# A change to a kernel

A Trainium2 kernel in raw Bass for eight cores. Each change is traced through the code before it is run; then its result is given, and at the end why.

## The inputs

From the reference program:

~~~python
kernel_name = 'mk_adj_preln_d4_adj_r2_3b94be'
~~~

The reference program's inputs, by name, type and shape, before any split over the cores:

~~~text
x: float32 [8, 1024, 128]
adj: int32 [1024, 1024]
L0_gnn_Ws: float32 [128, 64]
L0_gnn_Wt: float32 [128, 64]
L0_gnn_Wc: float32 [128, 128]
L1_gnn_Wq: float32 [128, 128]
L1_gnn_Wk: float32 [128, 128]
L1_gnn_Wv: float32 [128, 128]
L1_gnn_Wo: float32 [128, 128]
L1_gnn_bo: float32 [128]
L2_gnn_W: float32 [128, 128]
L2_gnn_a: float32 [256, 1]
L2_gnn_node_weights: float32 [1024]
L2_gnn_node_bias: float32 [1024]
L2_gnn_ln_gamma: float32 [128]
L2_gnn_ln_beta: float32 [128]
L3_gnn_W: float32 [128, 128]
L3_gnn_a: float32 [256, 1]
~~~

## The kernel

This version passes the check below. Parts that the changes do not touch are left out, as marked.

~~~python
from contextlib import ExitStack
import numpy as np
import concourse.bass as bass
from concourse import mybir
from concourse.alu_op_type import AluOpType as ALU
ACT = mybir.ActivationFunctionType
F32, F16, BF16, I32 = mybir.dt.float32, mybir.dt.float16, mybir.dt.bfloat16, mybir.dt.int32
CORES = 8
P = 128
N = 1024
D = 128
T = N // P
HT = T // 2
HALF = N // 2
HEADS = 4
DH = D // HEADS
DK = 64
BIG = 1.0e30
EPS = 1e-5
ALPHA = 0.2
SPLIT = 64.0
VSCALE = 256.0
SHIFT = 1024.0
PBIAS = float(8 * np.log(2.0))
WK = 3
S2_BANK = 3
ACC_BANK = 5
ACC1_BANK = 7
SPARE_BANK = 5
VW = D + 1
LAG = 3
S1_RATE = 2.5
S1_LEAD = 2.0
WARM_UP = 56
PLACES = 6
DVE_LOW0 = (0, 2, 3, 5, 6)
ALL_DVE1 = 24
AW = 2 * (DH + 1)
ACT_ROWS = ((2, 0),)
DVE_MASK = ((2, 7), (3, 7), (3, 10), (3, 13), (3, 15))
S1_ROW0, S1_ROW1 = DK, 3 * DH
L1_BEFORE = ((3, ("LN", 1, 0)), (6, ("NR", 1, 0)))
L2_BEFORE = ((4, ("OT", 0)), (5, ("WO", 0)), (6, ("LN", 2, 0)), (8, ("NR", 2, 0)), (9, ("T", 2, 0)),
             (10, ("V", 2, 0), ("SC", 2, 0)), (11, ("LN2", 0)), (15, ("SV", 2, 0)), (16, ("SB", 2, 0)))
def make_schedule():
    sched = []
    def put(*items):
        sched.extend(items)
    def s1(layer, u, t, *key_halves):
        return [("S1", layer, u, t, kh) for kh in key_halves]
    put(("LN", 0, 0), ("LN", 0, 1), ("NR", 0, 0), ("T", 0, 0), ("QK", 0, 0, 0), ("QK", 0, 1, 0))
    put(("NR", 0, 1), ("MASK", 0), ("SET1",), ("QL", 0, 0, 0), ("T", 0, 1), ("TURN", 0), ("QK", 0, 1, 1), ("MASK", 1))
    put(*s1(0, 0, 0, 0), ("MASK", 2), *s1(0, 0, 1, 0), ("TURN", 1), *s1(0, 0, 2, 0), ("TURN", 2), ("MASK", 3))
    put(*s1(0, 0, 3, 0), ("TURN", 3), *s1(0, 0, 0, 1), *s1(0, 0, 1, 1), *s1(0, 0, 2, 1), ("V", 0, 0), *s1(0, 0, 3, 1))
    put(("QK", 0, 0, 1), ("QL", 0, 1, 0), ("WARM", 2, 7), ("M", 0, 0), ("QL", 0, 1, 1), ("VL", 0, 0), ("WARM", 4, 7))
    put(("QL", 0, 0, 1))
    put(("MASK", HT))
    steps = 2 * T
    beside = {s: [] for s in range(steps + LAG)}
    beside[1] += [("V", 0, 1), ("VL", 0, 1)]
    for i in range(HT):
        beside[2 * i] += s1(0, 1, i, 0, 1)
        beside[2 * i] += [("MASK", HT + i + 1)] if i + 1 < HT else []
        beside[2 * i + 1] += [("TURN", HT + i)]
    beside[T - 1] += [("M", 0, 1), ("FOLD",)]
    beside[3] += [("CONST1",)]
    beside[T + 1] += [("FOLD2",)]
    for later, *items in L1_BEFORE:
        beside[T + later] += items
    for s in range(steps + LAG):
        if s < steps:
            put(("S2", 0, s), ("EXP", 0, s))
        put(*beside[s])
        if 1 <= s <= steps:
            put(("LO", 0, s - 1))
# ... lines 76 to 85 left out
    put(("SHIFT",), ("BIAS", 1))
    waiting = [x for kh in range(2) for t in range(HT) for x in s1(1, 1, t, kh)]
    for u in range(2, 2 * HEADS):
        scores = [x for kh in range(2) for t in range(HT) for x in s1(1, u, t, kh)]
        waiting += scores[0:1] + [("M", 1, u - 1)] + scores[1:]
    waiting += [("M", 1, 2 * HEADS - 1)]
    steps = HT * 2 * HEADS
    half = steps // 2
    beside = {s: [] for s in range(steps + LAG)}
# ... lines 95 to 98 left out
    for s in range(steps + LAG):
# ... lines 100 to 102 left out
        rows = []
        while waiting and (owed >= 1 or waiting[0][0] == "M"):
            item = waiting.pop(0)
            if item[0] == "M":
# ... lines 107 to 131 left out
        beside = {s: [] for s in range(steps + LAG)}
# ... lines 133 to 151 left out
SCHEDULE = make_schedule()
ON_WORK_BANKS = ("FOLD", "T", "QK", "V", "TURN", "S1", "M", "OT", "WO", "SB", "SA", "SC", "FOLD2")
WORK = [item for item in SCHEDULE if item[0] in ON_WORK_BANKS]
def nth(*item):
    return [x for x in SCHEDULE if x[0] == item[0]].index(item) + 1
HELD_BANK = {("QK", 0, 1, 0): 3, ("QK", 0, 1, 1): 4, ("T", 1, 0): 5, ("T", 1, 1): 3, ("QK", 1, 1, 1): 4, ("V", 1, 0): 6,
             ("V", 1, 1): 5, ("QK", 1, 0, 1): 7, ("V", 0, 0): 5, ("QK", 0, 0, 1): 6,
             ("SB", 2, 0): 4, ("SB", 2, 1): 7, ("SB", 3, 0): 4, ("SB", 3, 1): 7}
ROTATED = [item for item in WORK if item not in HELD_BANK]
def use_no(*item):
    return WORK.index(item)
def low_cols(layer, s, vector):
    if layer == 0:
        return slice(0, HALF) if (s % 8 in DVE_LOW0 or s == 2 * T - 1) == vector else None
    return slice(0, 2 * HALF) if (s >= ALL_DVE1) == vector else None
LOWS = [item for item in SCHEDULE if item[0] == "LO"]
def nth_low(layer, s, vector):
    return sum(low_cols(*x[1:], vector) is not None for x in LOWS[:LOWS.index(("LO", layer, s)) + 1])
MASKED = [item for item in SCHEDULE if item[0] == "ZM"]
def nth_masked(layer, s):
    same = [x for x in MASKED if (x[1:] in DVE_MASK) == ((layer, s) in DVE_MASK)]
    return same.index(("ZM", layer, s)) + 1
def acc_place(hf, n):
    if n < 3:
        return (ACC_BANK if hf == 0 else ACC_BANK + 2), n * VW
    return ACC_BANK + 1, hf * VW
def tiles_of(hf):
    return slice(hf * HT, (hf + 1) * HT)
def cols_of(hf):
    return slice(hf * HALF, (hf + 1) * HALF)
def tile_cols(t):
    return slice(t * P, (t + 1) * P)
def build(nc, x, adj, w, out):
    with ExitStack() as ctx:
        def sb(name, shape, dt=F32):
            return ctx.enter_context(nc.sbuf_tensor(name, shape, dt))
        def sem(name):
            return ctx.enter_context(nc.semaphore(name))
        x_sb = sb("x_sb", [P, T, D])
        adj_sb = sb("adj_sb", [P, T, N], I32)
        mask_a = sb("mask_a", [P, T, N], BF16)
# ... lines 193 to 212 left out
        q_b, k_b = sb("q_b", [DK + 1, N], F16), sb("k_b", [DK + 1, N], F16)
# ... lines 214 to 219 left out
        st_k = [sb(f"st_k{h}", [S1_ROW1 + 1, N], F16) for h in range(HEADS)]
# ... lines 221 to 244 left out
        def later(k, blocks=1):
            return adj_sb[:, k:k + blocks].bitcast(F32).rearrange("p a (b c) -> p (a b) c", c=HALF)
# ... lines 247 to 249 left out
        bank = ctx.enter_context(nc.psum_tensor("bank", [P, 8, HALF], F32))
# ... lines 251 to 253 left out
        adj_in = [sem(f"adj_in{k}") for k in range(T)]
        out_done = sem("out_done")
        idents, blank, rows_set = sem("idents"), sem("blank"), sem("rows_set")
        consts = sem("consts")
        folded, shift_ready = sem("folded"), sem("shift_ready")
        stat_s, var_ready, eps_s, rstd_ready, ln_ready = (
            sem("stat_s"), sem("var_ready"), sem("eps_s"), sem("rstd_ready"), sem("ln_ready"))
        stat2_s, var2_ready, eps2_s, rstd2_ready, offset_ready, n2_ready, scaled_s, v2_ready = (
            sem("stat2_s"), sem("var2_ready"), sem("eps2_s"), sem("rstd2_ready"), sem("offset_ready"), sem("n2_ready"),
            sem("scaled_s"), sem("v2_ready"))
        wk_full = sem("wk_full")
        h_ready = sem("h_ready")
        hi_ready, qk_ready, v_hi, v_lo = sem("hi_ready"), sem("qk_ready"), sem("v_hi"), sem("v_lo")
        raw_ready, v3_ready = sem("raw_ready"), sem("v3_ready")
        st_in = [[[sem(f"st_{name}{h}_{hf}") for hf in range(2)] for h in range(HEADS)] for name in "qk"]
        masked, turned_out = sem("masked"), sem("turned_out")
        s1_done, m_row = sem("s1_done"), sem("m_row")
        s2_full, exp_done = sem("s2_full"), sem("exp_done")
        lo_dve, lo_pool, av_done = sem("lo_dve"), sem("lo_pool"), sem("av_done")
        rec_s, x_out = sem("rec_s"), sem("x_out")
        rec1_s, o_ready, ot_ready, bias_in, wo_out = (
            sem("rec1_s"), sem("o_ready"), sem("ot_ready"), sem("bias_in"), sem("wo_out"))
        gate_s = sem("gate_s")
        sc_read, sv_s, sv_ready = sem("sc_read"), sem("sv_s"), sem("sv_ready")
        sc_ready = sem("sc_ready")
        g_done, c_s, c_ready, cb_full, d_ready = sem("g_done"), sem("c_s"), sem("c_ready"), sem("cb_full"), sem("d_ready")
        z_done, zm_dve, zm_pool, p_done = sem("z_done"), sem("zm_dve"), sem("zm_pool"), sem("p_done")
        hp_s, pos_s, neg_s, elu_ready = sem("hp_s"), sem("pos_s"), sem("neg_s"), sem("elu_ready")
        def wait_rows(eng, layer, hf):
            if layer == 0:
                eng.wait_ge(x_in[hf], 16)
            elif layer == 2:
                eng.wait_ge(wo_out, nth("WO", hf))
            else:
                eng.wait_ge(x_out, {1: 0, 3: 2}[layer] + hf + 1)
        def wait_released(eng, kind, *at):
            if kind == "T":
                eng.wait_ge(h_ready, nth(kind, *at))
            elif kind == "QK":
                eng.wait_ge(qk_ready, nth("QL", *at))
            elif kind == "V" and at[0] < 2:
                eng.wait_ge(v_lo, nth("VL", *at))
            elif kind == "V" and at[0] == 2:
                eng.wait_ge(raw_ready, at[1] + 1)
            elif kind == "V":
                eng.wait_ge(v3_ready, at[1] + 1)
            elif kind == "TURN":
                eng.wait_ge(turned_out, nth(kind, *at))
            elif kind == "S1":
                eng.wait_ge(s1_done, nth(kind, *at))
            elif kind == "M":
                eng.wait_ge(m_row, nth(kind, *at))
            elif kind == "OT":
                eng.wait_ge(ot_ready, nth(kind, *at))
            elif kind == "WO":
                eng.wait_ge(wo_out, nth(kind, *at))
            elif kind == "SA":
                eng.wait_ge(d_ready, nth("SA", *at))
            elif kind == "SC":
                eng.wait_ge(sc_read, nth(kind, *at))
            elif kind == "FOLD":
                eng.wait_ge(folded, 1)
            elif kind == "FOLD2":
                eng.wait_ge(folded, 2)
        def work_bank(*item):
            return bank[:, HELD_BANK[item] if item in HELD_BANK else ROTATED.index(item) % WK]
        def wait_low(eng, layer, s):
            if low_cols(layer, s, True):
                eng.wait_ge(lo_dve, nth_low(layer, s, True))
            if low_cols(layer, s, False):
                eng.wait_ge(lo_pool, nth_low(layer, s, False))
        def wait_masked(eng, layer, s):
            eng.wait_ge(zm_dve if (layer, s) in DVE_MASK else zm_pool, nth_masked(layer, s))
        def previous(kind, layer, s, places):
            steps = [item for item in SCHEDULE if item[0] == kind and (item[1] < 2) == (layer < 2)]
            n = steps.index((kind, layer, s)) - places
            return steps[n][1:] if n >= 0 else None
        def place(layer, s, places):
            return ((2 * T if layer % 2 else 0) + s) % places
        def s2_bank(layer, s):
            return bank[:, S2_BANK + s % 2] if layer == 0 else \
                bank[:, S2_BANK + s % 2 * 2:S2_BANK + s % 2 * 2 + 2]
# ... lines 336 to 349 left out
            def stack(i, hf, h):
                sp.wait_ge(qk_ready, nth("QL", 1, i, hf))
                high, low, dst = high1[i], low1[i], (st_q, st_k)[i]
                rows = slice(h * DH, (h + 1) * DH)
                for n, src in enumerate((high, high, low) if i == 0 else (high, low, high)):
                    sp.dma_start(dst[h][n * DH:(n + 1) * DH, cols_of(hf)], src[rows, cols_of(hf)])\
                        .then_inc(st_in[i][h][hf], 16)
            def store(hf):
                sp.wait_ge(x_out, 5 + hf)
                sp.dma_start(out.rearrange("(t p) d -> p t d", p=P)[:, tiles_of(hf)], x_sb[:, tiles_of(hf)])\
                    .then_inc(out_done, 16)
# ... lines 361 to 375 left out
        def _(pe):
            def take(*item):
                if item not in HELD_BANK:
                    n = ROTATED.index(item)
                    if n >= WK:
                        wait_released(pe, *ROTATED[n - WK])
                return work_bank(*item)
            def transpose_rows(layer, hf):
                bk = take("T", layer, hf)
                for n in range(HT):
                    pe.wait_ge(ln_ready, HT * (nth("NR", layer, hf) - 1) + n + 1)
                    last = pe.transpose(bk[:, tile_cols(n)], hn[:, hf * HT + n], ident_f[:])
                last.then_inc(wk_full, 1)
            def project_qk(layer, i, hf):
                bk = take("QK", layer, i, hf)
                if layer == 0:
                    pe.wait_ge(w0_in[("q0", "k0")[i]], 16)
                else:
                    pe.wait_ge(w_in[1], 16 * 5)
                pe.wait_ge(h_ready, nth("T", layer, hf))
                weight = w_sb[("q", "k")[i] + str(layer)]
                pe.matmul(bk, weight[:], h_t[:, cols_of(hf)], start=True, stop=True).then_inc(wk_full, 1)
            def project_v(layer, hf):
                bk = take("V", layer, hf)
                if layer == 0:
                    pe.wait_ge(w0_in["v0"], 16)
                elif layer == 1:
                    pe.wait_ge(consts, 1)
                    pe.wait_ge(x_out, nth("OUT", 0, 1))
                pe.wait_ge(h_ready, nth("T", layer, hf))
                for n in range(HT):
                    last = pe.matmul(bk[:, tile_cols(n)], h_t[:, tile_cols(hf * HT + n)], w_sb[f"v{layer}"][:],
                                     start=(n == 0), stop=(n == HT - 1), skip_group_check=True)
                last.then_inc(wk_full, 1)
            def turn_mask(k):
                bk = take("TURN", k).bitcast(BF16)
                pe.wait_ge(masked, k + 1)
                for t in range(T):
                    last = pe.transpose(bk[:, tile_cols(t)], mask_a[:, k, tile_cols(t)], ident_b[:])
                last.then_inc(wk_full, 1)
            def query_scores(layer, u, t, kh):
                bk = take("S1", layer, u, t, kh)
                if layer == 0:
                    pe.wait_ge(qk_ready, nth("QL", 0, 0, u))
                    pe.wait_ge(hi_ready, nth("QK", 0, 1, kh))
                    pe.matmul(bk, q_a[:, tile_cols(u * HT + t)], k_a[:, cols_of(kh)], start=True, stop=True)\
                        .then_inc(wk_full, 1)
                else:
                    hf, h = divmod(u, HEADS)
                    if u < 3:
                        pe.wait_ge(hi_ready, max(nth("QK", 1, 0, hf), nth("QK", 1, 1, kh)))
                        rows = slice(h * DH, (h + 1) * DH)
                        q, k = high1[0][rows], high1[1][rows]
                    else:
                        pe.wait_ge(st_in[0][h][hf], 3 * 16)
                        pe.wait_ge(st_in[1][h][kh], 3 * 16)
                        q, k = st_q[h][0:S1_ROW1], st_k[h][0:S1_ROW1]
                    pe.matmul(bk, q[:, tile_cols(hf * HT + t)], k[:, cols_of(kh)], start=True, stop=True)\
                        .then_inc(wk_full, 1)
            def maxima_row(layer, u):
                bk = take("M", layer, u)
                row = S1_ROW0 if layer == 0 else S1_ROW1
                pe.wait_ge(s1_done, max(nth("S1", layer, u, t, 1) for t in range(HT)))
                for n in range(HT):
                    last = pe.matmul(bk[row:row + 1, tile_cols(n)], mx[:, layer, u, n:n + 1], ident_h[:], start=(n == 0),
                                     stop=(n == HT - 1), skip_group_check=True)
                last.then_inc(wk_full, 1)
            def key_scores(layer, s):
                dst = s2_bank(layer, s)
                if s >= 2:
                    pe.wait_ge(exp_done, nth("EXP", layer, s - 2))
                pe.wait_ge(rows_set, layer + 1)
                if layer == 0:
                    hf, kt = divmod(s, T)
                    pe.wait_ge(qk_ready, max(nth("QL", 0, 1, kh) for kh in range(2)))
                    pe.wait_ge(qk_ready, nth("QL", 0, 0, hf))
                    pe.wait_ge(m_row, nth("M", 0, hf))
                    pe.wait_ge(turned_out, hf * HT + HT)
                    pe.matmul(dst, ident_b[:], mask_t[:, kt, cols_of(hf)], start=True, stop=False)
                    pe.matmul(dst, k_a[:, tile_cols(kt)], q_a[:, cols_of(hf)], start=False, stop=False)
                    pe.matmul(dst, k_b[:, tile_cols(kt)], q_b[:, cols_of(hf)], start=False, stop=True)\
                        .then_inc(s2_full, 1)
                else:
                    u, j = divmod(s, HT)
                    hf, h = divmod(u, HEADS)
                    pe.wait_ge(m_row, nth("M", 1, u))
                    if s == 0:
                        pe.wait_ge(qk_ready, nth("QL", 1, 1, 1))
                    if s == 1:
                        pe.wait_ge(v_lo, nth("VL", 1, 1))
                    pe.wait_ge(st_in[0][h][hf], 3 * 16)
                    pe.wait_ge(st_in[1][h][j // 2], 3 * 16)
                    for i in range(2):
                        kt = 2 * j + i
                        pe.matmul(dst[:, i], ident_b[:], mask_t[:, kt, cols_of(hf)], start=True, stop=False)
                        last = pe.matmul(dst[:, i], st_k[h][:, tile_cols(kt)], st_q[h][:, cols_of(hf)],
                                         start=False, stop=True)
                    last.then_inc(s2_full, 1)
            def weigh_values0(s):
                hf, kt = divmod(s, T)
                pe.wait_ge(v_lo, nth("VL", 0, kt // HT))
                pe.wait_ge(exp_done, nth("EXP", 0, s))
                wait_low(pe, 0, s)
                at = place(0, s, PLACES)
                if s == 0:
                    pe.wait_ge(qk_ready, nth("QL", 0, 0, 1))
                for n in range(HT):
                    if hf == 1 and kt == 0 and n == 3:
# ... lines 484 to 494 left out
            def weigh_values1(s):
                u, j = divmod(s, HT)
                h = u % HEADS
                pe.wait_ge(v_lo, nth("VL", 1, j // 2))
                pe.wait_ge(exp_done, nth("EXP", 1, s))
                wait_low(pe, 1, s)
                if j == 0 and u > 0:
                    pe.wait_ge(o_ready, u)
                if s == 0:
                    pe.wait_ge(qk_ready, nth("QL", 1, 0, 1))
                at, width = place(1, s, PLACES), AW
                for i in range(2):
# ... lines 507 to 515 left out
            def turn_heads(hf):
                bk = take("OT", hf)
                pe.wait_ge(o_ready, (hf + 1) * HEADS)
                for n in range(HT):
                    last = pe.transpose(bk[:, tile_cols(n)], o[:, n], ident_f[:])
                last.then_inc(wk_full, 1)
            def project_heads(hf):
                bk = take("WO", hf)
                pe.wait_ge(ot_ready, nth("OT", hf))
                for n in range(HT):
                    last = pe.matmul(bk[:, tile_cols(n)], o_t[:, tile_cols(n)], w_sb["o1"][:], start=(n == 0),
                                     stop=(n == HT - 1), skip_group_check=True)
                last.then_inc(wk_full, 1)
            def fold_weights():
                bk = take("FOLD")
                pe.wait_ge(w_in[2], 16 * 9)
                pe.wait_ge(w_in[3], 16 * 3)
                pe.wait_ge(rows_set, 2)
                pe.wait_ge(consts, 1)
                pe.matmul(bk[:, 0:D], ones_f[:], w_sb["v2"][:], start=True, stop=False, skip_group_check=True)
                pe.matmul(bk[:, D:D + 2], w_sb["vt3"][:], w_sb["a3"][:], start=False, stop=False, skip_group_check=True)
                pe.matmul(bk[:, D + 2:D + 4], w_sb["vt2"][:], w_s2[:, 0:2], start=False, stop=True,
                          skip_group_check=True).then_inc(wk_full, 1)
            def sum_vectors():
                bk = take("FOLD2")
                pe.wait_ge(folded, 1)
                pe.matmul(bk[:, 0:6], ones_f[:], w_s2[:], start=True, stop=True).then_inc(wk_full, 1)
            def score_columns(layer, hf):
                bk = take("SC", layer, hf)
                pe.wait_ge(folded, 1)
                pe.wait_ge(h_ready, nth("T", layer, hf))
                pair = w_s2[:, 4:6] if layer == 2 else w_s3[:]
                for n in range(HT):
                    last = pe.matmul(bk[:, 2 * n:2 * n + 2], h_t[:, tile_cols(hf * HT + n)], pair, start=(n == 0),
                                     stop=(n == HT - 1), skip_group_check=True)
                last.then_inc(wk_full, 1)
            def spread_s2(layer, hf):
                bk = take("SB", layer, hf)
                if hf == 0 and layer == 2:
                    pe.wait_ge(exp_done, nth("EXP", 1, HT * 2 * HEADS - 2))
                if hf == 0 and layer == 3:
                    pe.wait_ge(z_done, 2 * T)
                pe.wait_ge(sv_ready, nth("SV", layer, hf))
                for n in range(HT):
                    t = hf * HT + n
                    last = pe.matmul(bk[:, tile_cols(n)], s2_h[:, t:t + 1].to_broadcast([P, P]), ident_h[:],
                                     start=(n == 0), stop=(n == HT - 1), skip_group_check=True)
                last.then_inc(wk_full, 1)
            def spread_s1(layer, hf):
                bk = take("SA", layer, hf)
                pe.wait_ge(sv_ready, nth("SV", layer, hf))
                for n in range(HT):
                    t = hf * HT + n
                    last = pe.matmul(bk[:, tile_cols(n)], s_col[:, t, 0:1].to_broadcast([P, P]), ident_s1[:],
                                     start=(n == 0), stop=(n == HT - 1), skip_group_check=True)
                last.then_inc(wk_full, 1)
            def spread_c(layer, hf):
                pe.wait_ge(c_ready, nth("C", layer, hf))
                if hf == 1:
                    pe.wait_ge(g_done, nth("G", layer, 1, HT - 1, 0))
                for n in range(HT):
                    last = pe.matmul(bank[:, S2_BANK + hf, tile_cols(n)], c_col[:, hf, n:n + 1].to_broadcast([P, P]),
                                     ident_h[:], start=(n == 0), stop=(n == HT - 1), skip_group_check=True)
                last.then_inc(cb_full, 1)
# ... lines 580 to 601 left out
            def keep_warm(products, at=SPARE_BANK):
                for _ in range(products):
                    pe.matmul(bank[:, at], ident_b[:], mask_a[:, 0, 0:HALF], start=True, stop=True)
# ... lines 605 to 646 left out
            def full(*item):
                act.wait_ge(wk_full, use_no(*item) + 1)
                return work_bank(*item)
            def negative_rows(layer, hf):
                act.wait_ge(var_ready, nth("LN", layer, hf))
                for n in range(HT):
                    t = hf * HT + n
                    act.activation(hn[:, t], x_sb[:, t], ACT.Identity, bias=mean_var[:, hf, n, 0:1], scale=-1.0)\
                        .then_inc(ln_ready, 1)
            def rectify(layer, hf):
                bk = full("T", layer, hf)
                sign = -1.0 if (layer, hf) in ACT_ROWS else 1.0
                act.activation(h_t[:, cols_of(hf)], bk, ACT.Relu, scale=sign).then_inc(h_ready, 1)
            def high_qk(layer, i, hf):
                bk = full("QK", layer, i, hf)
                dst = (q_a, k_a)[i] if layer == 0 else high1[i]
                act.activation(dst[:, cols_of(hf)], bk, ACT.Copy, scale=SPLIT).then_inc(hi_ready, 1)
# ... lines 664 to 677 left out
            def mask_out(k):
                bk = full("TURN", k).bitcast(BF16)
                act.activation(mask_t[:, :, tile_cols(k)], bk.rearrange("p (t c) -> p t c", t=T), ACT.Copy)\
                    .then_inc(turned_out, 1)
            def probabilities(layer, s):
                act.wait_ge(s2_full, nth("S2", layer, s))
                src, at = s2_bank(layer, s), place(layer, s, PLACES)
                width = HALF if layer == 0 else 2 * HALF
                scale = 1.0 / SPLIT ** 2 / (1.0 if layer == 0 else float(np.sqrt(DH)))
                before = previous("EXP", layer, s, PLACES)
                if before is not None:
                    act.wait_ge(av_done, nth("AV", *before))
                flat = src if layer == 0 else src.rearrange("p a b -> p (a b)")
                act.activation(p32[:, at, 0:width], flat, ACT.Exp, scale=scale).then_inc(exp_done, 1)
            def place_maxima(layer, u):
                bk = full("M", layer, u)
                if layer == 0:
                    dst, row = q_b, slice(S1_ROW0, S1_ROW0 + 1)
                    cols = cols_of(u)
                else:
                    dst, row = st_q[u % HEADS], slice(S1_ROW1, S1_ROW1 + 1)
                    cols = cols_of(u // HEADS)
                unit = SPLIT ** 2 * (1.0 if layer == 0 else float(np.sqrt(DH)))
                act.activation(dst[row, cols], bk[row], ACT.Copy, scale=-1.0, bias=PBIAS * unit / SHIFT).then_inc(m_row, 1)
            def gat_probabilities(layer, s):
                hf, kt = divmod(s, T)
                wait_masked(act, layer, s)
                if layer == 3 or s >= 4:
                    act.wait_ge(av_done, nth("AV", *previous("AV", layer, s, 4)))
                act.activation(p_gat[:, s % 4], zm[:, s % 4], ACT.Exp, bias=s_col[:, kt, 1:2]).then_inc(p_done, 1)
            def heads_out(hf):
                bk = full("OT", hf)
                act.activation(o_t[:], bk, ACT.Copy).then_inc(ot_ready, 1)
            def normalise_values(hf):
                act.wait_ge(offset_ready, hf + 1)
                for n in range(HT):
                    t = hf * HT + n
                    last = act.activation(raw[:, t], raw[:, t], ACT.Identity, bias=offset[:, hf, n:n + 1],
                                          scale=rstd[:, hf, n:n + 1])
                last.then_inc(n2_ready, 1)
            def row_scores(layer, hf):
                bk = full("SA", layer, hf)
                if layer == 3:
                    act.wait_ge(z_done, nth("Z", 2, hf * T + T - 1))
                act.activation(d_all[:, hf], bk, ACT.Copy).then_inc(d_ready, 1)
            def columns(layer, hf):
                act.wait_ge(sv_ready, nth("SV", layer, hf))
                tiles = tiles_of(hf)
                s2 = s_col[:, tiles, 1:2]
                act.activation(s2_fall[:, tiles].unsqueeze(2), s2, ACT.Copy, scale=ALPHA - 1.0).then_inc(sc_ready, 1)
            def elu(hf):
                act.wait_ge(hp_s, hf + 1)
                act.activation(neg[:], hp[:], ACT.Relu, scale=-1.0).then_inc(neg_s, 1)
                act.wait_ge(neg_s, hf + 1)
                act.activation(neg[:], neg[:], ACT.Exp, scale=-1.0).then_inc(elu_ready, 1)
# ... lines 733 to 761 left out
        def _(dve):
            def full(*item):
                dve.wait_ge(wk_full, use_no(*item) + 1)
                return work_bank(*item)
            def norm_stats(layer, hf):
                wait_rows(dve, layer, hf)
                for n in range(HT):
                    last = dve.bn_stats(stats[:, hf, n], x_sb[:, hf * HT + n])
                last.then_inc(stat_s, 1)
                dve.wait_ge(stat_s, nth("LN", layer, hf))
                for n in range(HT):
                    last = dve.bn_aggr(mean_var[:, hf, n], stats[:, hf, n])
                last.then_inc(var_ready, 1)
            def norm_rows(layer, hf):
# ... lines 776 to 781 left out
                for n in range(HT):
                    t, mean = hf * HT + n, mean_var[:, hf, n, 0:1]
                    if layer < 2:
                        dve.tensor_scalar(hn[:, t], x_sb[:, t], mean, rstd[:, hf, n:n + 1], ALU.subtract, ALU.mult)\
                            .then_inc(ln_ready, 1)
                    else:
                        dve.tensor_scalar(hn[:, t], x_sb[:, t], mean, None, ALU.subtract).then_inc(ln_ready, 1)
            def value_stats(hf):
                dve.wait_ge(raw_ready, hf + 1)
                for n in range(HT):
                    last = dve.bn_stats(stats[:, hf, n], raw[:, hf * HT + n])
                last.then_inc(stat2_s, 1)
                dve.wait_ge(stat2_s, hf + 1)
                for n in range(HT):
                    last = dve.bn_aggr(mean_var[:, hf, n], stats[:, hf, n])
                last.then_inc(var2_ready, 1)
            def fold_inputs():
                dve.wait_ge(w_in[2], 16 * 9)
                dve.tensor_scalar(w_s2[:, 0:2], w_sb["a2"][:], w_sb["gammac2"][:], None, ALU.mult)
                dve.tensor_scalar(w_s2[:, 2:4], w_sb["a2"][:], w_sb["betac2"][:], None, ALU.mult)
                dve.wait_ge(w_in[1], 16 * 5)
                dve.tensor_scalar(w_sb["v1"][:], w_sb["v1"][:], VSCALE, None, ALU.mult).then_inc(consts, 1)
            def fold_weights():
                bk = full("FOLD")
                dve.tensor_scalar(gate1[:], w_sb["gate2"][:], 1.0, None, ALU.add)
                dve.tensor_copy(col_sum[:], bk[:, 0:D])
                dve.tensor_copy(w_s3[:], bk[:, D:D + 2])
                dve.tensor_copy(w_s2[:, 4:6], bk[:, D + 2:D + 4]).then_inc(folded, 1)
            def vector_sums():
                dve.tensor_copy(w_s2_sums[:], full("FOLD2")[:, 0:6]).then_inc(folded, 1)
                dve.wait_ge(folded, 2)
                dve.tensor_tensor(s_shift[:], w_sb["shift2"][:].unsqueeze(2).to_broadcast([P, T, 2]),
                                  w_s2_sums[:, 4:6].unsqueeze(1).to_broadcast([P, T, 2]), ALU.mult).then_inc(folded, 1)
            def read_columns(layer, hf):
                cols = full("SC", layer, hf)[:, 0:2 * HT].rearrange("p (t s) -> p t s", s=2)
# ... lines 817 to 828 left out
            def score_values(layer, hf):
                s = s_col[:, tiles_of(hf)]
                def each_token(v):
                    return v.unsqueeze(2).to_broadcast([P, HT, 2])
                def each_score(v):
                    return v.unsqueeze(1).to_broadcast([P, HT, 2])
                if layer == 2:
# ... lines 836 to 842 left out
                    dve.wait_ge(rstd2_ready, hf + 1)
                    dve.tensor_tensor(s, s, each_token(rstd[:, hf]), ALU.mult).then_inc(sv_s, 1)
                    dve.wait_ge(sv_s, 5 * hf + 4)
                    dve.tensor_tensor(s, s, each_score(w_s2_sums[:, 2:4]), ALU.add).then_inc(sv_s, 1)
# ... lines 847 to 850 left out
            def rest(dst, product, scale, high):
                return dve.scalar_tensor_tensor(out=dst, in0=product, scalar=scale, in1=high, op0=ALU.mult,
                                                op1=ALU.subtract)
            def low_qk(layer, i, hf):
                bk = full("QK", layer, i, hf)
                cols = cols_of(hf)
                dve.wait_ge(hi_ready, nth("QK", layer, i, hf))
                if layer == 1:
                    rest(low1[i][:, cols], bk, SPLIT, high1[i][:, cols]).then_inc(qk_ready, 1)
                elif i == 0:
                    dve.tensor_copy(q_b[0:DK, cols], q_a[0:DK, cols])
                    rest(q_a[DK:P, cols], bk[DK:P], SPLIT, q_a[DK:P, cols]).then_inc(qk_ready, 1)
                else:
                    rest(k_b[0:DK, cols], bk[0:DK], SPLIT, k_a[0:DK, cols]).then_inc(qk_ready, 1)
            def low_v(layer, hf):
                bk = full("V", layer, hf)
                tiles = tiles_of(hf)
                dve.wait_ge(v_hi, nth("V", layer, hf))
                if layer == 0:
                    rest(v0[:, tiles, VW:], bk.rearrange("p (t d) -> p t d", t=HT), VSCALE, v0[:, tiles, 0:D])\
                        .then_inc(v_lo, 1)
                else:
                    dve.tensor_tensor(v1[:, :, tiles, DH + 1:AW - 1].rearrange("p h t d -> p t h d"),
                                      bk.rearrange("p (t h d) -> p t h d", t=HT, h=HEADS),
                                      v1[:, :, tiles, 0:DH].rearrange("p h t d -> p t h d"),
                                      ALU.subtract).then_inc(v_lo, 1)
            def gate_values(hf):
                bk = full("V", 2, hf)
                dve.wait_ge(shift_ready, 1)
                dve.wait_ge(folded, 1)
                dve.wait_ge(gate_s, hf + 1)
                for n in range(HT):
                    t = hf * HT + n
                    last = dve.scalar_tensor_tensor(out=raw[:, t], in0=bk[:, tile_cols(n)], scalar=gate[:, t:t + 1],
                                                    in1=shifted[:, t], op0=ALU.mult, op1=ALU.add)
                last.then_inc(raw_ready, 1)
            def make_mask(k):
                dve.wait_ge(adj_in[k], 16)
                dve.tensor_scalar(mask_a[:, k], adj_sb[:, k], 0.0, -BIG, ALU.is_le, ALU.mult).then_inc(masked, 1)
            def row_maxima(layer, u, t, kh):
                bk = full("S1", layer, u, t, kh)
                hf = u if layer == 0 else u // HEADS
                if layer == 0:
                    dve.wait_ge(masked, hf * HT + t + 1)
                if kh == 0:
                    least, dst = -3.0e38, mx_half[:, layer, u, t:t + 1]
                else:
                    dve.wait_ge(s1_done, nth("S1", layer, u, t, 0))
                    least, dst = mx_half[:, layer, u, t:t + 1], mx[:, layer, u, t:t + 1]
                dve.tensor_tensor_reduce(junk[:, nth("S1", layer, u, t, kh) % WK], bk, mask_a[:, hf * HT + t, cols_of(kh)],
                                         1.0 / SHIFT, least, ALU.add, ALU.max, dst).then_inc(s1_done, 1)
            def low_parts(layer, s):
                dve.wait_ge(exp_done, nth("EXP", layer, s))
                at, cols = place(layer, s, PLACES), low_cols(layer, s, True)
                dve.tensor_tensor(p_lo[:, at, cols], p32[:, at, cols], p_hi[:, at, cols], ALU.subtract)\
                    .then_inc(lo_dve, 1)
# ... lines 907 to 919 left out
            def add_rows(layer, hf):
                rows = lambda n: x_sb[:, hf * HT + n]
                divide_rows(layer, hf, rows, rows).then_inc(x_out, 1)
# ... lines 923 to 936 left out
            def add_heads(hf):
                bk = full("WO", hf)
                dve.wait_ge(bias_in, hf + 1)
                xs = x_sb[:, tiles_of(hf)]
                dve.tensor_tensor(xs, xs, bk.rearrange("p (t d) -> p t d", t=HT), ALU.add).then_inc(wo_out, 1)
            def gat_out(hf):
                divide_rows(2, hf, lambda n: hp[:, n], lambda n: v2[:, hf * HT + n, 0:D]).then_inc(hp_s, 1)
                dve.wait_ge(hp_s, hf + 1)
                xs = x_sb[:, tiles_of(hf)]
                dve.scalar_tensor_tensor(out=xs, in0=hp[:], scalar=0.0, in1=xs, op0=ALU.max, op1=ALU.add)\
                    .then_inc(pos_s, 1)
            def elu(hf):
                xs = x_sb[:, tiles_of(hf)]
                dve.wait_ge(elu_ready, hf + 1)
                dve.wait_ge(pos_s, hf + 1)
                dve.scalar_tensor_tensor(out=xs, in0=neg[:], scalar=-1.0, in1=xs, op0=ALU.add, op1=ALU.add)\
                    .then_inc(x_out, 1)
            def neighbour_maxima(layer, hf, t, kh):
                n = nth("G", layer, hf, t, kh)
                bk = full("SB", layer, kh)
                if n > 2:
                    dve.wait_ge(g_done, n - 2)
                dve.tensor_tensor_reduce(junk_g[:, n % 2], bk, mask_a[:, hf * HT + t, cols_of(kh)],
                                         1.0, -3.0e38, ALU.add, ALU.max, g_max[:, hf * HT + t, kh:kh + 1])\
                    .then_inc(g_done, 1)
            def shifts(layer, hf):
# ... lines 963 to 966 left out
                both = g_max[:, tiles_of(hf)]
                dve.tensor_tensor(g_both[:, hf].unsqueeze(2), both[:, :, 0:1], both[:, :, 1:2], ALU.max).then_inc(c_s, 1)
                dve.wait_ge(c_s, done + 1)
                dve.scalar_tensor_tensor(out=fall[:, hf].unsqueeze(2), in0=s1, scalar=ALPHA - 1.0,
                                         in1=g_both[:, hf].unsqueeze(2), op0=ALU.mult, op1=ALU.subtract).then_inc(c_s, 1)
                dve.wait_ge(c_s, done + 2)
                dve.scalar_tensor_tensor(out=c_col[:, hf], in0=g_both[:, hf], scalar=-ALPHA, in1=fall[:, hf], op0=ALU.mult,
                                         op1=ALU.min).then_inc(c_ready, 1)
            def exponents(layer, s):
                hf, kt = divmod(s, T)
                dve.wait_ge(d_ready, nth("SA", layer, hf))
                dve.wait_ge(cb_full, nth("CB", layer, hf))
                dve.wait_ge(sc_ready, nth("SV", layer, 1))
                if layer == 3 or s >= 4:
                    wait_masked(dve, *previous("ZM", layer, s, 4))
                dve.scalar_tensor_tensor(out=z[:, s % 4], in0=d_all[:, hf], scalar=s2_fall[:, kt:kt + 1],
                                         in1=bank[:, S2_BANK + hf], op0=ALU.max, op1=ALU.add).then_inc(z_done, 1)
            def masked_exponents(layer, s):
                hf, kt = divmod(s, T)
                dve.wait_ge(z_done, nth("Z", layer, s))
                if layer == 3 or s >= 4:
                    before = previous("ZM", layer, s, 4)
                    dve.wait_ge(p_done, nth("EXP", *before) - nth("EXP", 2, 0) + 1)
                dve.tensor_tensor(zm[:, s % 4], z[:, s % 4], mask_t[:, kt, cols_of(hf)], ALU.add).then_inc(zm_dve, 1)
            for kind, *at in SCHEDULE:
# ... lines 992 to 1002 left out
                    score_values(*at)
                elif kind == "NR":
                    norm_rows(*at)
                elif kind == "QL":
                    low_qk(*at)
                elif kind == "VL":
                    low_v(*at)
                elif kind == "V" and at[0] == 2:
                    gate_values(at[1])
                elif kind == "MASK":
                    make_mask(*at)
                elif kind == "S1":
                    row_maxima(*at)
                elif kind == "LO" and low_cols(*at, True):
                    low_parts(*at)
                elif kind == "OUT":
                    if at[0] in (0, 3):
                        add_rows(*at)
                    elif at[0] == 1:
# ... lines 1022 to 1039 left out
        def _(pool):
            def constants():
                for ident in (ident_f, ident_b, ident_h):
                    pool.memset(ident[:], 0.0).then_inc(blank, 1)
                pool.memset(minus_half[:], -0.5).then_inc(blank, 1)
                for k, ident in enumerate((ident_f, ident_b, ident_h)):
                    pool.wait_ge(blank, k + 1)
                    last = pool.affine_select(out=ident[:], in_=ident[:], compare_op=ALU.not_equal, fill=1.0, base=0,
                                              pattern=[[-1, P]], channel_multiplier=1)
                last.then_inc(idents, 1)
                pool.wait_ge(blank, 4)
                pool.wait_ge(idents, 1)
                pool.memset(k_b[DK:DK + 1, :], SHIFT).then_inc(blank, 1)
                pool.wait_ge(blank, 5)
                pool.memset(v0[:, :, D:VW], VSCALE).then_inc(rows_set, 1)
            def constants1():
                pool.wait_ge(rows_set, 1)
                pool.wait_ge(ln_ready, HT * nth("NR", 0, 1))
                for h in range(HEADS):
                    pool.memset(st_k[h][S1_ROW1:S1_ROW1 + 1, :], SHIFT).then_inc(blank, 1)
                pool.wait_ge(blank, 5 + HEADS)
                pool.memset(ident_s1[:], 0.0).then_inc(blank, 1)
                pool.wait_ge(blank, 6 + HEADS)
                pool.affine_select(out=ident_s1[:], in_=ident_s1[:], compare_op=ALU.not_equal, fill=1.0 - ALPHA, base=0,
                                   pattern=[[-1, P]], channel_multiplier=1).then_inc(blank, 1)
                pool.wait_ge(blank, 7 + HEADS)
                pool.memset(ones_f[:], 1.0)
                pool.memset(v1[:, :, :, DH:DH + 1], VSCALE)
                pool.memset(v1[:, :, :, AW - 1:AW], 0.0)
                pool.memset(v2[:, :, D:VW], 1.0)
                pool.memset(v3[:, :, D:VW], 1.0).then_inc(rows_set, 1)
            def inverse_root(layer, hf):
                pool.wait_ge(var_ready, nth("LN", layer, hf))
                pool.tensor_scalar(var_eps[:, hf], mean_var[:, hf, :, 1], EPS, None, ALU.add).then_inc(eps_s, 1)
                pool.wait_ge(eps_s, nth("LN", layer, hf))
                pool.tensor_tensor(rstd[:, hf], var_eps[:, hf], minus_half[:], ALU.pow).then_inc(rstd_ready, 1)
                if layer == 2:
                    pool.wait_ge(folded, 1)
                    pool.wait_ge(rstd_ready, nth("LN", 2, hf))
                    pool.tensor_tensor(gate[:, tiles_of(hf)], gate1[:, tiles_of(hf)], rstd[:, hf], ALU.mult).then_inc(gate_s, 1)
            def value_root(hf):
                pool.wait_ge(var2_ready, hf + 1)
                pool.tensor_scalar(var_eps[:, hf], mean_var[:, hf, :, 1], EPS, None, ALU.add).then_inc(eps2_s, 1)
                pool.wait_ge(eps2_s, 2 * hf + 1)
                pool.tensor_tensor(rstd[:, hf], var_eps[:, hf], minus_half[:], ALU.pow).then_inc(rstd2_ready, 1)
                pool.tensor_scalar(offset[:, hf], mean_var[:, hf, :, 0], -1.0, None, ALU.mult).then_inc(eps2_s, 1)
                pool.wait_ge(eps2_s, 2 * hf + 2)
                pool.wait_ge(rstd2_ready, hf + 1)
                pool.tensor_tensor(offset[:, hf], offset[:, hf], rstd[:, hf], ALU.mult).then_inc(offset_ready, 1)
            def low_parts(layer, s):
                pool.wait_ge(exp_done, nth("EXP", layer, s))
                at, cols = place(layer, s, PLACES), low_cols(layer, s, False)
                pool.tensor_tensor(p_lo[:, at, cols], p32[:, at, cols], p_hi[:, at, cols], ALU.subtract)\
                    .then_inc(lo_pool, 1)
            def node_shifts():
                pool.wait_ge(folded, 1)
                pool.wait_ge(ln_ready, HT * nth("NR", 1, 1))
                pool.wait_ge(av_done, 2 * T)
                pool.tensor_tensor(shifted, col_sum[:].unsqueeze(1).to_broadcast([P, T, D]),
                                   w_sb["shift2"][:].unsqueeze(2).to_broadcast([P, T, D]), ALU.mult)\
                    .then_inc(shift_ready, 1)
            def add_bias(hf):
                pool.wait_ge(w_in[1], 16 * 5)
                pool.wait_ge(ln_ready, HT * nth("NR", 1, 1))
                xs = x_sb[:, tiles_of(hf)]
                pool.tensor_tensor(xs, xs, w_sb["b1"][:].unsqueeze(1).to_broadcast([P, HT, D]), ALU.add)\
                    .then_inc(bias_in, 1)
            def scale_values(hf):
                pool.wait_ge(w_in[2], 16 * 9)
                pool.wait_ge(n2_ready, hf + 1)
                if hf == 1:
                    pool.wait_ge(v2_ready, 1)
                pool.tensor_tensor(scaled[:], raw[:, tiles_of(hf)], w_sb["gamma2"][:].unsqueeze(1).to_broadcast([P, HT, D]),
                                   ALU.mult).then_inc(scaled_s, 1)
                pool.wait_ge(scaled_s, hf + 1)
                pool.tensor_tensor(v2[:, tiles_of(hf), 0:D], scaled[:],
                                   w_sb["beta2"][:].unsqueeze(1).to_broadcast([P, HT, D]), ALU.add).then_inc(v2_ready, 1)
            def masked_exponents(layer, s):
                hf, kt = divmod(s, T)
                pool.wait_ge(z_done, nth("Z", layer, s))
                if layer == 3 or s >= 4:
                    before = previous("ZM", layer, s, 4)
                    pool.wait_ge(p_done, nth("EXP", *before) - nth("EXP", 2, 0) + 1)
                pool.tensor_tensor(zm[:, s % 4], z[:, s % 4], mask_t[:, kt, cols_of(hf)], ALU.add).then_inc(zm_pool, 1)
            constants()
            for kind, *at in SCHEDULE:
                if kind == "LN":
                    inverse_root(*at)
                elif kind == "SET1":
                    constants1()
                elif kind == "LO" and low_cols(*at, False):
                    low_parts(*at)
                elif kind == "BIAS":
                    add_bias(*at)
                elif kind == "SHIFT":
                    node_shifts()
                elif kind == "LN2":
                    value_root(*at)
# ... lines 1138 to 1141 left out
def kernel(x, adj, L0_gnn_Ws, L0_gnn_Wt, L0_gnn_Wc, L1_gnn_Wq, L1_gnn_Wk, L1_gnn_Wv, L1_gnn_Wo, L1_gnn_bo, L2_gnn_W,
# ... lines 1143 to 1145 left out
    def rows(v):
        return np.broadcast_to(np.asarray(v)[None, :], (P, len(v)))
# ... lines 1148 to 1162 left out
    def given(name, v):
        return nc.dram_tensor("in_" + name, v.shape, mybir.dt.from_np(v.dtype), kind="ExternalInput").ap()
# ... lines 1165 to 1167 left out
    out = nc.dram_tensor("out", (N, D), F32, kind="ExternalOutput").ap()
# ... lines 1169 to 1173 left out
~~~

## The check

Each version is built for the chip and then run in the instruction-level simulator with its race detector on. The run must end, and the outputs must be finite and agree with the reference within bounds. A version can fail by a data race, a semaphore race, a deadlock, NaN or inf, wrong values, a read of memory that it has not written, or a refusal by the build. The simulator fills memory that was never written with NaN and refuses most reads of bytes that still belong to an earlier tile. The race detector takes semaphore waits and drains, with what follows from them, as order. Queue order serves between TensorE's matmuls and transposes, except in the row-tile case below; on another engine it does not order a compute instruction's write after an earlier compute instruction's read, whatever the distance. It also counts as data races, when nothing orders them, two engines on one PSUM bank and 32-partition quadrant, reads included; two matmuls from different row tiles of one tiling mode into one bank and quadrant; and two Pool instructions in which different Q7 cores both read or both write the same 16 partitions, the cores being counted from each operand's start partition. A wait on an engine's compute instruction covers its earlier compute instructions. Most reads of SBUF or PSUM bytes last written under another tensor's name are refused, padding included.

## Change 1, to the kernel above

~~~diff
--- before.py
+++ after.py
@@ -21,6 +21,7 @@
 SPLIT = 64.0
 VSCALE = 256.0
 SHIFT = 1024.0
+SHIFT_PAIR = float(np.array([SHIFT, SHIFT], np.float16).view(np.float32)[0])
 PBIAS = float(8 * np.log(2.0))
 WK = 3
 S2_BANK = 3
@@ -49,21 +50,18 @@
     def s1(layer, u, t, *key_halves):
         return [("S1", layer, u, t, kh) for kh in key_halves]
     put(("LN", 0, 0), ("LN", 0, 1), ("NR", 0, 0), ("T", 0, 0), ("QK", 0, 0, 0), ("QK", 0, 1, 0))
-    put(("NR", 0, 1), ("MASK", 0), ("SET1",), ("QL", 0, 0, 0), ("T", 0, 1), ("TURN", 0), ("QK", 0, 1, 1), ("MASK", 1))
-    put(*s1(0, 0, 0, 0), ("MASK", 2), *s1(0, 0, 1, 0), ("TURN", 1), *s1(0, 0, 2, 0), ("TURN", 2), ("MASK", 3))
-    put(*s1(0, 0, 3, 0), ("TURN", 3), *s1(0, 0, 0, 1), *s1(0, 0, 1, 1), *s1(0, 0, 2, 1), ("V", 0, 0), *s1(0, 0, 3, 1))
-    put(("QK", 0, 0, 1), ("QL", 0, 1, 0), ("WARM", 2, 7), ("M", 0, 0), ("QL", 0, 1, 1), ("VL", 0, 0), ("WARM", 4, 7))
-    put(("QL", 0, 0, 1))
-    put(("MASK", HT))
+    put(("NR", 0, 1), ("MASK", 0), ("QL", 0, 0, 0), ("T", 0, 1), ("TURN", 0), *[("MASK", k) for k in range(1, T)])
+    put(*s1(0, 0, 0, 0), ("QK", 0, 1, 1), *s1(0, 0, 1, 0), ("TURN", 1), *s1(0, 0, 2, 0), ("TURN", 2), *s1(0, 0, 0, 1))
+    put(("TURN", 3), *s1(0, 0, 3, 0), *s1(0, 0, 1, 1), ("V", 0, 0), *s1(0, 0, 2, 1), *s1(0, 0, 3, 1), ("QK", 0, 0, 1))
+    put(("QL", 0, 1, 0), ("WARM", 2, 7), ("M", 0, 0), ("VL", 0, 0), ("QL", 0, 1, 1), ("WARM", 3, 7), ("QL", 0, 0, 1))
     steps = 2 * T
     beside = {s: [] for s in range(steps + LAG)}
     beside[1] += [("V", 0, 1), ("VL", 0, 1)]
     for i in range(HT):
         beside[2 * i] += s1(0, 1, i, 0, 1)
-        beside[2 * i] += [("MASK", HT + i + 1)] if i + 1 < HT else []
         beside[2 * i + 1] += [("TURN", HT + i)]
     beside[T - 1] += [("M", 0, 1), ("FOLD",)]
-    beside[3] += [("CONST1",)]
+    beside[3] += [("SET1",), ("CONST1",)]
     beside[T + 1] += [("FOLD2",)]
     for later, *items in L1_BEFORE:
         beside[T + later] += items
@@ -266,7 +264,7 @@
         hi_ready, qk_ready, v_hi, v_lo = sem("hi_ready"), sem("qk_ready"), sem("v_hi"), sem("v_lo")
         raw_ready, v3_ready = sem("raw_ready"), sem("v3_ready")
         st_in = [[[sem(f"st_{name}{h}_{hf}") for hf in range(2)] for h in range(HEADS)] for name in "qk"]
-        masked, turned_out = sem("masked"), sem("turned_out")
+        masked_dve, masked_pool, turned_out = sem("masked_dve"), sem("masked_pool"), sem("turned_out")
         s1_done, m_row = sem("s1_done"), sem("m_row")
         s2_full, exp_done = sem("s2_full"), sem("exp_done")
         lo_dve, lo_pool, av_done = sem("lo_dve"), sem("lo_pool"), sem("av_done")
@@ -286,6 +284,11 @@
                 eng.wait_ge(wo_out, nth("WO", hf))
             else:
                 eng.wait_ge(x_out, {1: 0, 3: 2}[layer] + hf + 1)
+        def wait_mask(eng, k):
+            if k == 0:
+                eng.wait_ge(masked_dve, 1)
+            else:
+                eng.wait_ge(masked_pool, k)
         def wait_released(eng, kind, *at):
             if kind == "T":
                 eng.wait_ge(h_ready, nth(kind, *at))
@@ -409,7 +412,7 @@
                 last.then_inc(wk_full, 1)
             def turn_mask(k):
                 bk = take("TURN", k).bitcast(BF16)
-                pe.wait_ge(masked, k + 1)
+                wait_mask(pe, k)
                 for t in range(T):
                     last = pe.transpose(bk[:, tile_cols(t)], mask_a[:, k, tile_cols(t)], ident_b[:])
                 last.then_inc(wk_full, 1)
@@ -447,7 +450,7 @@
                 pe.wait_ge(rows_set, layer + 1)
                 if layer == 0:
                     hf, kt = divmod(s, T)
-                    pe.wait_ge(qk_ready, max(nth("QL", 0, 1, kh) for kh in range(2)))
+                    pe.wait_ge(qk_ready, nth("QL", 0, 1, kt // HT))
                     pe.wait_ge(qk_ready, nth("QL", 0, 0, hf))
                     pe.wait_ge(m_row, nth("M", 0, hf))
                     pe.wait_ge(turned_out, hf * HT + HT)
@@ -459,6 +462,7 @@
                     u, j = divmod(s, HT)
                     hf, h = divmod(u, HEADS)
                     pe.wait_ge(m_row, nth("M", 1, u))
+                    pe.wait_ge(consts, 1)
                     if s == 0:
                         pe.wait_ge(qk_ready, nth("QL", 1, 1, 1))
                     if s == 1:
@@ -799,6 +803,8 @@
                 dve.wait_ge(w_in[2], 16 * 9)
                 dve.tensor_scalar(w_s2[:, 0:2], w_sb["a2"][:], w_sb["gammac2"][:], None, ALU.mult)
                 dve.tensor_scalar(w_s2[:, 2:4], w_sb["a2"][:], w_sb["betac2"][:], None, ALU.mult)
+                for h in range(HEADS):
+                    dve.memset(st_k[h][S1_ROW1:S1_ROW1 + 1, :].bitcast(F32), SHIFT_PAIR)
                 dve.wait_ge(w_in[1], 16 * 5)
                 dve.tensor_scalar(w_sb["v1"][:], w_sb["v1"][:], VSCALE, None, ALU.mult).then_inc(consts, 1)
             def fold_weights():
@@ -886,12 +892,12 @@
                 last.then_inc(raw_ready, 1)
             def make_mask(k):
                 dve.wait_ge(adj_in[k], 16)
-                dve.tensor_scalar(mask_a[:, k], adj_sb[:, k], 0.0, -BIG, ALU.is_le, ALU.mult).then_inc(masked, 1)
+                dve.tensor_scalar(mask_a[:, k], adj_sb[:, k], 0.0, -BIG, ALU.is_le, ALU.mult).then_inc(masked_dve, 1)
             def row_maxima(layer, u, t, kh):
                 bk = full("S1", layer, u, t, kh)
                 hf = u if layer == 0 else u // HEADS
                 if layer == 0:
-                    dve.wait_ge(masked, hf * HT + t + 1)
+                    wait_mask(dve, hf * HT + t)
                 if kh == 0:
                     least, dst = -3.0e38, mx_half[:, layer, u, t:t + 1]
                 else:
@@ -1009,7 +1015,7 @@
                     low_v(*at)
                 elif kind == "V" and at[0] == 2:
                     gate_values(at[1])
-                elif kind == "MASK":
+                elif kind == "MASK" and at[0] == 0:
                     make_mask(*at)
                 elif kind == "S1":
                     row_maxima(*at)
@@ -1049,25 +1055,24 @@
                 last.then_inc(idents, 1)
                 pool.wait_ge(blank, 4)
                 pool.wait_ge(idents, 1)
-                pool.memset(k_b[DK:DK + 1, :], SHIFT).then_inc(blank, 1)
+                pool.memset(k_b[DK:DK + 1, :].bitcast(F32), SHIFT_PAIR).then_inc(blank, 1)
                 pool.wait_ge(blank, 5)
                 pool.memset(v0[:, :, D:VW], VSCALE).then_inc(rows_set, 1)
             def constants1():
                 pool.wait_ge(rows_set, 1)
-                pool.wait_ge(ln_ready, HT * nth("NR", 0, 1))
-                for h in range(HEADS):
-                    pool.memset(st_k[h][S1_ROW1:S1_ROW1 + 1, :], SHIFT).then_inc(blank, 1)
-                pool.wait_ge(blank, 5 + HEADS)
                 pool.memset(ident_s1[:], 0.0).then_inc(blank, 1)
-                pool.wait_ge(blank, 6 + HEADS)
+                pool.wait_ge(blank, 6)
                 pool.affine_select(out=ident_s1[:], in_=ident_s1[:], compare_op=ALU.not_equal, fill=1.0 - ALPHA, base=0,
                                    pattern=[[-1, P]], channel_multiplier=1).then_inc(blank, 1)
-                pool.wait_ge(blank, 7 + HEADS)
+                pool.wait_ge(blank, 7)
                 pool.memset(ones_f[:], 1.0)
                 pool.memset(v1[:, :, :, DH:DH + 1], VSCALE)
                 pool.memset(v1[:, :, :, AW - 1:AW], 0.0)
                 pool.memset(v2[:, :, D:VW], 1.0)
                 pool.memset(v3[:, :, D:VW], 1.0).then_inc(rows_set, 1)
+            def make_mask(k):
+                pool.wait_ge(adj_in[k], 16)
+                pool.tensor_scalar(mask_a[:, k], adj_sb[:, k], 0.0, -BIG, ALU.is_le, ALU.mult).then_inc(masked_pool, 1)
             def inverse_root(layer, hf):
                 pool.wait_ge(var_ready, nth("LN", layer, hf))
                 pool.tensor_scalar(var_eps[:, hf], mean_var[:, hf, :, 1], EPS, None, ALU.add).then_inc(eps_s, 1)
@@ -1125,6 +1130,8 @@
             for kind, *at in SCHEDULE:
                 if kind == "LN":
                     inverse_root(*at)
+                elif kind == "MASK" and at[0] > 0:
+                    make_mask(*at)
                 elif kind == "SET1":
                     constants1()
                 elif kind == "LO" and low_cols(*at, False):
~~~

### Trace

1. Hunks in order.
   - `SHIFT_PAIR` added.
   - Schedule: prologue reordered, `MASK` 1..7 moved up, `("WARM", 4, 7)` becomes 3, `SET1` moved to `beside[3]`.
   - `masked` split into `masked_dve` and `masked_pool`; `wait_mask` used by `turn_mask` and `row_maxima`.
   - `key_scores`: layer 0 waits for one key half; layer 1 gains `consts`.
   - `fold_inputs` on Vector writes row 96 of `st_k`.
   - Masks 1..7 go to Pool.
   - `k_b` row memset becomes fp32; `constants1` loses four memsets and the `ln_ready` wait, and its `blank` counts shrink.

2. Constant. fp16 1024 is 0x6400, so the pair is 0x64006400. As fp32 its exponent field is 200: a finite number near 2^73, held exactly. `k_b[DK:DK + 1, :]` has 1024 fp16 elements, giving 512 fp32 words; `st_k` rows likewise. Start partitions are 64 and 96, and row lengths are multiples of four bytes. Each half-word reads back as 1024, under the same tensor name.

3. Mask counts. Pool's schedule order is MASK 1..7, so `masked_pool` reads k after mask k. `wait_mask(0)` needs `masked_dve` 1, k=1 needs 1, k=4 needs 4, k=7 needs 7. Each semaphore has one incrementing engine. Pool's operands are SBUF: int32 `adj_sb` in, bf16 `mask_a` out; no PSUM operand. `is_le` and `mult` give -1e30 or 0. The Trainium skill says that GpSimd elementwise work is slower than Vector's and cannot touch PSUM; it does not list these ops as excluded.

4. Does any reader rely on masks formerly made by Vector? Vector's layer-0 maxima wait on masks 0..3 for u=0 and 4..7 for u=1, so later Vector reads in layer 1 and `neighbour_maxima` follow all eight. TensorE's `turn_mask` waits per block. `keep_warm` reads block 0 after TURN 0. All covered.

5. Pool now reads `adj_sb`; are later overwrites through `later(k)` ordered? TensorE's `av_done` 2T stands behind its TURN 4..7 and so behind `masked_pool` 7, and the writers through `later(k)`, in layers 2 and 3, come after it. The buffer definitions are partly left out; the printed chain keeps the old strength.

6. `blank`. Three idents and `minus_half` give 4, `k_b` 5, `ident_s1` 6, its `affine_select` 7. Waits are 4, 5, 6, 7: consistent. Removing the start-96 Pool memsets also removes a differing core assignment; the remaining start-64 `k_b` memset is fenced by waits on both sides. The remaining `constants1` operands use all partitions.

7. What did the removed `ln_ready` wait protect? SET1 now stands at step 3, behind Pool's LO 1 (`DVE_LOW0` omits 1), whose wait is `exp_done` 2. EXP follows S2, which waits `m_row`, which follows the kh=1 scores, which need T(0,1) and all of `ln_ready`. The old order is still implied.

8. `st_k` row readers. `query_scores` for layer 1 reads rows 0..95 only. `key_scores` for layer 1 reads row 96, and waits `consts` 1. That increment sits on a later Vector instruction than the four memsets, and the check covers earlier ones. `stack` DMAs write rows 0..95, disjoint from row 96.

9. `rows_set` 2 arrives later. FOLD at `beside[7]` and layer-1 S2 wait for it. SET1 waits only on `rows_set` 1 and its own `blank`, so nothing circular is added. CONST1 still precedes FOLD.

10. Rotated uses on WK=3: T00 0, QK000 1, T01 2, TURN0 3, S1 t0k0 4, t1k0 5, TURN1 6, t2k0 7, TURN2 8, t0k1 9, TURN3 10, t3k0 11, t1k1 12, t2k1 13, t3k1 14, M00 15.
    - Use 4 waits QL(0,0,0), which Vector issues before any S1.
    - Use 5 waits T01's rectification; use 7 waits `s1_done` 1; use 9 waits TURN1's copy; use 11 TURN2's copy; use 14 waits use 11, `s1_done` 5.
    - QK(0,1,1) lies between uses 4 and 5 and needs `h_ready` 2; Scalar's T01 precedes its TURN0. The first kh=1 score needs `hi_ready` 3, after that QK.
    - Pool's masks wait only on `adj_in` after the two LN items, so Vector's maxima get them. No cycle appears in the printed part.

11. Maxima order: t0k0 1, t1k0 2, t2k0 3, t0k1 4, t3k0 5, t1k1 6, t2k1 7, t3k1 8. Each kh=1 waits its own kh=0 number, and M waits 8. Is `junk` slot reuse at distance 3 ordered? S1 #4 is use 9, so TensorE has waited for releases through use 6, including #1 at use 4. #7 at use 13 has waited through 10, including #4 at 9. #9 at use 16 has waited through 13, including #6 at 12. Ordered.

12. The weakened wait. QL order is (0,0,0)=1, (0,1,0)=2, (0,1,1)=3, (0,0,1)=4. Held QK(0,1,0) is in bank 3, QK(0,1,1) in bank 4, and held uses take no release wait.
    - S2 s=0 writes bank 3 after `qk_ready` 2: Vector has read bank 3.
    - S2 s=1 writes bank 4, and its own wait is again 2. Could Vector still be reading bank 4 in QL(0,1,1)? The old code waited for 3. VL(0,0) now precedes that QL, so the danger is real unless TensorE waits elsewhere.
    - Between S2 0 and S2 1 stands `beside[0]`, with S1(0,1,0,0). `query_scores` there executes `pe.wait_ge(qk_ready, nth("QL", 0, 0, u))` with u=1, which is 4. TensorE's queue passes it before S2 1, so bank 4 is free.
    - s=4..7 read key half 1 and wait 3; s=8..15 repeat it. The `k_b` row 64 is under `rows_set` 1.

13. Other held banks: V(0,0) in 5 and QK(0,0,1) in 6. The first AV waits `v_lo` and `qk_ready` 4 before using banks 5 and 6. WARM uses bank 7, where nothing printed reads during the prologue.

14. Weighing. No fault follows from the printed lines. The riskiest access is S2 s=1 into bank 4, closed by the u=1 wait for `qk_ready` 4 in `beside[0]`. Residual risk lies in the fp16-to-fp32 bitcast, Pool's int32 mask operation and omitted lines. The forecast is a pass.

Verdict before the run: it passes the check (chance of passing: 82 in 100).

### Result

The version passed the check. It also gave the right result on a Trainium2 chip.

## Why change 1 passed

A near version failed with a data race:

~~~text
RaceCondition: Serialization hazard (Pool instruction with Q7 core 6 writing SBUF partitions 96-111 then Pool instruction with Q7 core 0 writing SBUF partitions 96-111): the earlier instruction is Pool instruction #26 and engine Pool is only synchronized with Pool instructions through #21 when the current instruction issues; two Q7 cores both reading, or both writing, the same 16 SBUF partitions at the same time can corrupt data and hang the Pool engine (seen on trn2 hardware). Make the Pool engine wait for the earlier instruction's completion before it issues the current one.
Earlier instruction:
[cut]
~~~

From that version to this one:

~~~diff
--- before.py
+++ after.py
@@ -463,4 +463,5 @@
                     hf, h = divmod(u, HEADS)
                     pe.wait_ge(m_row, nth("M", 1, u))
+                    pe.wait_ge(consts, 1)
                     if s == 0:
                         pe.wait_ge(qk_ready, nth("QL", 1, 1, 1))
@@ -803,4 +804,6 @@
                 dve.tensor_scalar(w_s2[:, 0:2], w_sb["a2"][:], w_sb["gammac2"][:], None, ALU.mult)
                 dve.tensor_scalar(w_s2[:, 2:4], w_sb["a2"][:], w_sb["betac2"][:], None, ALU.mult)
+                for h in range(HEADS):
+                    dve.memset(st_k[h][S1_ROW1:S1_ROW1 + 1, :].bitcast(F32), SHIFT_PAIR)
                 dve.wait_ge(w_in[1], 16 * 5)
                 dve.tensor_scalar(w_sb["v1"][:], w_sb["v1"][:], VSCALE, None, ALU.mult).then_inc(consts, 1)
@@ -1058,13 +1061,9 @@
             def constants1():
                 pool.wait_ge(rows_set, 1)
-                pool.wait_ge(ln_ready, HT * nth("NR", 0, 1))
-                for h in range(HEADS):
-                    pool.memset(st_k[h][S1_ROW1:S1_ROW1 + 1, :].bitcast(F32), SHIFT_PAIR).then_inc(blank, 1)
-                pool.wait_ge(blank, 5 + HEADS)
                 pool.memset(ident_s1[:], 0.0).then_inc(blank, 1)
-                pool.wait_ge(blank, 6 + HEADS)
+                pool.wait_ge(blank, 6)
                 pool.affine_select(out=ident_s1[:], in_=ident_s1[:], compare_op=ALU.not_equal, fill=1.0 - ALPHA, base=0,
                                    pattern=[[-1, P]], channel_multiplier=1).then_inc(blank, 1)
-                pool.wait_ge(blank, 7 + HEADS)
+                pool.wait_ge(blank, 7)
                 pool.memset(ones_f[:], 1.0)
                 pool.memset(v1[:, :, :, DH:DH + 1], VSCALE)
~~~

The place that could most easily break is the constant row 96 of `st_k`. A one-partition Pool operand `st_k[h][S1_ROW1:S1_ROW1 + 1, :]` starts at partition 96, and Q7 cores are counted from the operand's start, so core 0 writes partitions 96-111. A full-height Pool write there uses core 6. The check counts the cores that way, and the message reports cores 6 and 0 on those partitions.

The near version kept the four `st_k` memsets in `constants1`, which now runs at `beside[3]`, behind Pool's masks and its first low part, `LO` 1. Its message names core 6 writing 96-111 in Pool instruction #26, then core 0, with Pool synchronized only through #21. The pair's text is cut, but of the printed Pool writes only the `st_k` memsets start at partition 96, so the later one is one of them. The last Pool write before SET1 is `LO` 1, five Pool instructions after mask 3, which Pool knows to be complete through `turned_out` 4 and `exp_done`; 26 less 21 is the same five. The memsets' own waits, `rows_set` 1 and `ln_ready`, are on no such recent Pool write.

This version moves the row to Vector: `dve.memset(st_k[h][S1_ROW1:S1_ROW1 + 1, :].bitcast(F32), SHIFT_PAIR)`. The reader is ordered by `pe.wait_ge(consts, 1)`, whose increment follows on Vector. The first Pool write of `constants1` is then `ident_s1[:]`, on all partitions. In the kernel before the change, SET1 preceded every Pool `LO` and Pool made no masks.

The trace in hindsight. The forecast was right. Steps 6 and 8 decided it: step 6 saw that the start-96 Pool memsets were gone and why that matters, "a differing core assignment", and step 8 closed the Vector row with `consts`. Step 6 gave it one clause and did not link it to the masks and `LO` 1 that now run on Pool ahead of SET1.

Step 11's "#9 at use 16 has waited through 13" holds on a recount: the take of ROTATED 16 waits for the release of 13, M(0,0) is 15, and V(0,0), QK(0,0,1) and QK(0,1,1) are held, so 16 is S1 #9, 13 is #7 and 12 is #6. 

The pass settles the bitcast and Pool mask doubts in step 14; the chip run was right too. Step 5 partly rested on left-out buffer lines.

To carry over. When full-height work moves onto Pool, or a Pool block moves later among it, check each Pool operand that starts off partition 0 for a wait on the earlier Pool instructions covering the same 16 partitions; if its writer moves to another engine, check that the reader waits for that engine.
